# A change to a kernel

A Trainium2 kernel in raw Bass. Each change is traced through the code before it is run; then its result is given, and at the end why.

## The inputs

From the reference program:

~~~python
kernel_name = 'mk_flamingo_gated_d4_seqx_r8_96be85'
~~~

The reference program's inputs, by name, type and shape:

~~~text
x: float32 [4, 256, 256]
ctx_1024: float32 [4, 256, 128]
g_xattn: float32 [4]
g_ffn: float32 [4]
L0_xattn_Wq: float32 [128, 128]
L0_xattn_bq: float32 [128]
L0_xattn_Wk: float32 [128, 128]
L0_xattn_bk: float32 [128]
L0_ffn_gate_w: float32 [64, 256]
L0_ffn_w_gate: float32 [64, 256, 128]
L0_ffn_w_up: float32 [64, 256, 128]
L0_ffn_w_down: float32 [64, 128, 256]
L1_xattn_in_proj_w: float32 [256, 128]
L1_xattn_conv_w: float32 [256, 4]
L1_xattn_conv_b: float32 [256]
L1_xattn_x_proj_w: float32 [40, 256]
L1_xattn_dt_proj_w: float32 [256, 8]
L1_xattn_dt_proj_b: float32 [256]
L1_xattn_A_log: float32 [256, 16]
L1_xattn_D: float32 [256]
L1_ffn_A: float32 [64, 16, 256]
L1_ffn_B: float32 [64, 256, 16]
L1_ffn_W: float32 [256, 256]
L1_ffn_bias: float32 [256]
L2_xattn_Wq: float32 [256, 2048]
L2_xattn_Wk: float32 [128, 2048]
L2_xattn_Wv: float32 [128, 2048]
L2_xattn_Wo: float32 [2048, 256]
L2_xattn_gq: float32 [128]
L2_xattn_gk: float32 [128]
L2_ffn_Wr: float32 [8, 256]
L2_ffn_Wg: float32 [8, 176, 256]
L2_ffn_Wu: float32 [8, 176, 256]
L2_ffn_Wd: float32 [8, 256, 176]
L2_ffn_Wsg: float32 [352, 256]
L2_ffn_Wsu: float32 [352, 256]
L2_ffn_Wsd: float32 [256, 352]
L3_xattn_in_proj_w: float32 [256, 128]
L3_xattn_conv_w: float32 [256, 1, 4]
L3_xattn_conv_b: float32 [256]
L3_xattn_x_proj_w: float32 [40, 256]
L3_xattn_dt_proj_w: float32 [256, 8]
L3_xattn_dt_proj_b: float32 [256]
L3_xattn_A_log: float32 [256, 16]
L3_xattn_D: float32 [256]
L3_ffn_gate_w: float32 [32, 256]
L3_ffn_Wg: float32 [32, 256, 96]
L3_ffn_Wu: float32 [32, 256, 96]
L3_ffn_Wd: float32 [32, 96, 256]
L3_ffn_cWg: float32 [16, 256, 128]
L3_ffn_cWu: float32 [16, 256, 128]
L3_ffn_cWd: float32 [16, 128, 256]
~~~

## The kernel

This version passes the check below. Parts that the changes do not touch are left out, as marked.

~~~python
from contextlib import ExitStack
import concourse.bass as bass
from concourse import mybir
F32 = mybir.dt.float32
BF16 = mybir.dt.bfloat16
I32 = mybir.dt.int32
U32 = mybir.dt.uint32
ALU = mybir.AluOpType
ACT = mybir.ActivationFunctionType
AX_X = mybir.AxisListType.X
ds = bass.ds
P = 128
B, S, D = 4, 256, 256
C = 128
T = B * S
NT = T // P
HD = D // P
TPB = S // P
# ... lines 19 to 26 left out
        self.eng, self.sem, self.base, self.i, self.per, self.n = eng, sem, 0, None, 0, 0
# ... lines 28 to 41 left out
def flamingo_kernel(nc, A, out):
    with ExitStack() as ctx:
        def sb(name, shape, dt=F32):
            return ctx.enter_context(nc.sbuf_tensor(name, shape, dt))
        def sem(name):
            return ctx.enter_context(nc.semaphore(name))
        ctx.enter_context(nc.allow_non_contiguous_dma(reason="small parameters, loaded once"))
        bank = [ctx.enter_context(nc.psum_tensor(f"bank{i}", [P, HALF], F32)) for i in range(8)]
        x = sb("x", [P, NT, D])
        y = sb("y", [P, NT, D])
        yT = sb("yT", [P, HD, T])
        ctxT = sb("ctxT", [P, T])
        ident = sb("ident", [P, P])
# ... lines 55 to 97 left out
        def prep_sp(sp):
# ... lines 99 to 105 left out
            sp.dma_start(gates[:, 0, :], A["g_xattn"].rearrange("(a n) -> a n", a=1).to_broadcast([P, LAYERS])).then_inc(s_ld_g, 16)
            sp.dma_start(gates[:, 1, :], A["g_ffn"].rearrange("(a n) -> a n", a=1).to_broadcast([P, LAYERS])).then_inc(s_ld_g, 16)
# ... lines 108 to 162 left out
        def norm_dve(dve, k):
            for j in range(NT // 2):
                dve.wait_ge(s_rstd, NT // 2 * k + j + 1)
                for i in (2 * j, 2 * j + 1):
                    nc.vector.tensor_scalar(y[:, i, :], x[:, i, :], moments[:, i, 0:1], rstd[:, i:i + 1],
                                            ALU.subtract, ALU.mult).then_inc(s_y, 1)
# ... lines 169 to 190 left out
        def centered_dve(dve, rows):
# ... lines 192 to 194 left out
            nc.vector.tensor_scalar(rows, rows, moments[0:n, 0, 0:1], None, ALU.subtract).then_inc(s_center[0], 1)
# ... lines 196 to 222 left out
        DI, DS, DR, DC = 256, 16, 8, 4
        HC = DI // P
        NB = 4
        GB = DS // NB
# ... lines 227 to 272 left out
        s_ssm_B = [sem(f"s_ssm_B{r}") for r in range(2)]
        s_ssm_C = [sem(f"s_ssm_C{r}") for r in range(2)]
# ... lines 275 to 318 left out
        def ssm_in_pe(pe, m):
            if m:
                pe.wait_ge(s_ssm_y, B * HC)
                pe.wait_ge(s_f0_ye, PAIRS)
# ... lines 323 to 450 left out
        def ssm_row_sp(sp, m, b, g, k):
            dst, sems = ((ssm_B, s_ssm_B), (ssm_C, s_ssm_C))[k]
            src = bc_rows[m][ds(b, 1), k * DS + g * NB:k * DS + (g + 1) * NB, :].rearrange("a n l -> a (n l)")
            sp.dma_start(dst[:, g % 2, :], src.to_broadcast([P, NB * S])).then_inc(sems[g % 2], 16)
# ... lines 455 to 467 left out
        def ssm_in_product(dve, m, b, j):
            g, c = j // HC, j % HC
            q = m * GROUPS + b * GB * HC + j
            turns = (m * B + b) * (GB // 2) + g // 2
            dve.wait_ge(s_ssm_B[g % 2], turns * 16 + 16)
# ... lines 473 to 493 left out
        def ssm_hC(eng, ops, m, b, j):
            g = j // HC
            q = m * GROUPS + b * GB * HC + j
            turns = (m * B + b) * (GB // 2) + g // 2
            eng.wait_ge(s_ssm_h, q + 1)
            eng.wait_ge(s_ssm_C[g % 2], turns * 16 + 16)
            if not (isinstance(b, int) and b == 0 and j < 2):
                eng.wait_ge((s_ssm_sum, s_ssm_red)[m], b * GB * HC + (j - 1))
# ... lines 502 to 531 left out
        def ssm_out_dve(dve, m, b):
            for c in range(HC):
                dve.wait_ge(s_ssm_red, b * GB * HC + (GB - 1) * HC + c + 1)
                row = ssm_y[:, m, ds(b, 1), c, :].rearrange("p a l -> p (a l)")
                nc.vector.tensor_tensor(row, row, ssm_acc[:, c, :], ALU.add).then_inc(s_ssm_red_y, 1)
        def ssm_sum_dve(dve, m, b):
            dve.wait_ge(s_ssm_sum, m * GROUPS + (b + 1) * GB * HC)
            for c in range(HC):
                row = ssm_y[:, m, ds(b, 1), c, :].rearrange("p a l -> p (a l)")
                nc.vector.tensor_tensor(row, row, bank[6 + c][:, 0:S], ALU.add).then_inc(s_ssm_y, 1)
# ... lines 542 to 569 left out
        def gated_pe(pe, m, turned=None):
            for b in range(B):
# ... lines 572 to 574 left out
                for j in range(TPB):
                    for c in range(HC):
                        last = nc.tensor.transpose(bank[(b + 1) % 2][:, j * S + c * P:j * S + (c + 1) * P],
                                                   z_gate[:, TPB * b + c, j * P:(j + 1) * P], ident[:, :])
# ... lines 579 to 581 left out
        att_q = area(0, T)
        att_k = area(T, T)
        att_e = area(2 * T, 2, TPB, S)
        att_T = area(2 * T + 2 * TPB * S, 2, TPB, S)
# ... lines 586 to 598 left out
        def l0x_pe(pe):
# ... lines 600 to 611 left out
            logits = pair_logits(bank[2], E0, gwT)
# ... lines 613 to 640 left out
        def l0x_pe_turn(pe, b):
# ... lines 642 to 645 left out
            for j in range(TPB):
                for i in range(TPB):
                    last = nc.tensor.transpose(turned[:, j * S + i * P:j * S + (i + 1) * P],
                                               att_e[:, b % 2, i, j * P:(j + 1) * P], ident[:, :])
            last.then_inc(s_l0_attTp, 1)
        def l0x_pe_out(pe, b):
# ... lines 652 to 655 left out
            for i in range(TPB):
                for j in range(TPB):
                    last = nc.tensor.matmul(bank[b % 2][:, i * S:(i + 1) * S],
                                            yT[:, j, b * S + i * P:b * S + (i + 1) * P], att_T[:, b % 2, j, :],
# ... lines 660 to 693 left out
        def l0x_dve(dve):
# ... lines 695 to 703 left out
            def top(b):
# ... lines 705 to 707 left out
                nc.vector.tensor_reduce(att_top[:, b % 2, :], bank[2 + b % 2][:, :].rearrange("p (i n) -> p i n", i=TPB),
                                        AX_X, ALU.max, negate=True).then_inc(s_l0_top, 1)
# ... lines 710 to 729 left out
            nc.vector.scalar_tensor_tensor(out=rows, in0=bank[b % 2][:, :], scalar=tanh_g[:, 0, 0:1], in1=rows,
                                           op0=ALU.mult, op1=ALU.add).then_inc(s_l0_x, 1)
            norm_stats(dve, range(TPB * b, TPB * (b + 1)), s_l0_x, b + 1)
        E0, K0, CAP, F0 = 64, 8, 128, 128
        PAIRS = E0 // 2
        RING, WRING, TURN = 4, 8, 8
# ... lines 736 to 741 stand in the diff
        f0_left = area(at, NT, E0); at += NT * E0
        f0_eq = area(at, K0, E0); at += K0 * E0
        F0_W = at
        assert F0_W == F0_W_AT
        f0_wg = area(at, RING, 2, D); at += RING * 2 * D
        f0_wu = area(at, RING, 2, D); at += RING * 2 * D
        f0_wd = area(at, RING, 2, D); at += RING * 2 * D
        f0_xg = area(at, RING, 2, D); at += RING * 2 * D
# ... lines 750 to 753 left out
        f0_ye = area(at, RING, 2 * D); at += RING * 2 * D
        F0_END = at
        f0_more = area(F0_W, SUMS - 1, NT * D)
        f0_zero = f0_ye.rearrange("p r (i d) -> p (r i) d", d=D)
        r_rhs = f0_xg.rearrange("p r e d -> p (r e d)").rearrange("p (r k n) -> p r k n", r=2, k=K0)
        r_at = F0_W + 4 * RING * 2 * D
        r_oc = arena[:, r_at:r_at + 2 * K0 * CAP].rearrange("p (r k c) -> p r k c", r=2, k=K0)
        r_eq = arena[:, r_at + 2 * K0 * CAP:r_at + 2 * K0 * (CAP + E0)].rearrange("p (r k e) -> p r k e", r=2, k=K0)
        f0_mask = sb("f0_mask", [P, NT, E0], BF16)
        tri = sb("tri", [P, P], BF16)
        ones_b = sb("ones_b", [P, P], BF16)
        iota_e = sb("iota_e", [P, E0])
        iota_c = sb("iota_c", [P, CAP])
        token_1 = sb("token_1", [P, NT])
        slots = sb("slots", [P, E0], I32)
# ... lines 769 to 771 left out
        slot_w = sb("slot_w", [P, E0])
        put = sb("put", [P, E0], I32)
        slot_none = sb("slot_none", [P, E0])
# ... lines 775 to 791 left out
        f0_w_more = (x[:, :, :].rearrange("p (r e) d -> p r e d", e=2), y[:, :, :].rearrange("p (r e) d -> p r e d", e=2),
                     yT[:, :, :].rearrange("p h (r e d) -> p (h r) e d", r=2, e=2))
        def f0_weight(m, n):
            r = n % WRING
            return (f0_wg, f0_wu, f0_wd)[m][:, r] if r < RING else f0_w_more[m][:, r - RING]
        s_f0_xg = [sem(f"s_f0_xg{r}") for r in range(RING)]
# ... lines 798 to 805 left out
        s_f0_sum = [sem(f"s_f0_sum{a}") for a in range(SUMS)]
        def f0_added(eng, m):
            eng.wait_ge(s_f0_sum[m % SUMS], 16 * (m // SUMS + 1))
# ... lines 809 to 812 left out
        s_f0_more = [sem(f"s_f0_more{b}") for b in range(B)]
# ... lines 814 to 817 left out
        share, spent, f0_work = sum(cost) / PAIRS, 0.0, [[] for n in range(PAIRS)]
        for n in range(PAIRS):
            while todo and (spent + cost[0] / 2 <= share * (n + 1) or n == PAIRS - 1):
                if f0_work[n] and todo[0][0] == "group" and todo[0][2] == 0 and n < PAIRS - 1:
# ... lines 822 to 825 left out
        START = min(n for n in range(PAIRS) if f0_groups[n])
        def f0_const_pool(pool):
            nc.gpsimd.memset(f0_zero, 0.0).then_inc(s_f0_zero, 1)
            nc.gpsimd.iota(none_row[:, :], [[1, 1]], base=T + 1, channel_multiplier=1, allow_small_or_imprecise_dtypes=True)
            pool_link(nc.gpsimd.memset(tri[:, :], 1.0))
            nc.gpsimd.affine_select(out=tri[:, :], in_=tri[:, :], compare_op=ALU.is_gt, fill=0.0, base=0,
                                    pattern=[[1, P]], channel_multiplier=-1)
            nc.gpsimd.memset(ones_b[:, :], 1.0)
            nc.gpsimd.iota(iota_e[:, :], [[1, E0]], base=0, channel_multiplier=0, allow_small_or_imprecise_dtypes=True)
            nc.gpsimd.iota(iota_c[:, :], [[1, CAP]], base=0, channel_multiplier=0, allow_small_or_imprecise_dtypes=True)
            nc.gpsimd.iota(token_1[:, :], [[P, NT]], base=1, channel_multiplier=1,
                           allow_small_or_imprecise_dtypes=True).then_inc(s_f0_const, 1)
        def f0_weights_sp(sp):
            def load(n):
                for m, name in enumerate(("L0_ffn_w_gate", "L0_ffn_w_up", "L0_ffn_w_down")):
# ... lines 841 to 844 left out
                    sp.dma_start(f0_weight(m, n), src[:, ds(2 * n, 2), :]).then_inc(s_f0_w[n % WRING], 16)
            return load
        def f0_sp(sp):
            load = f0_weights_sp(sp)
            sp.wait_ge(s_f0_zero, 1)
            for rows in f0_sums[1:] + e_sums[1:]:
                sp.dma_start(rows[0:T, :].rearrange("(i p) d -> p i d", p=P), f0_zero).then_inc(s_f0_clear, 16)
            for rows in f0_sums + e_sums:
                sp.dma_start(rows[T:T + CAP, :], f0_zero[:, 0, :]).then_inc(s_f0_clear, 16)
            sp.wait_ge(s_l0_out, B)
            for n in range(RING):
                load(n)
            sp.wait_ge(s_l0_x, B)
            sp.dma_start(f0_sums[0][0:T, :].rearrange("(i p) d -> p i d", p=P), x[:, :, :]).then_inc(s_f0_init, 16)
            sp.wait_ge(s_y, 2 * NT)
            sp.dma_start(y_rows.rearrange("(i p) d -> p i d", p=P), y[:, :, :]).then_inc(s_f0_yrows, 16)
# ... lines 861 to 863 left out
            sp.dma_start(l1_bias[:, :], A["L1_ffn_bias"].rearrange("(a n) -> a n", a=1).to_broadcast([P, D])).then_inc(s_l1_ld, 16)
# ... lines 865 to 867 left out
            for n in range(RING, WRING):
# ... lines 869 to 874 left out
            for n in range(PAIRS):
                if n + WRING < PAIRS:
# ... lines 877 to 882 left out
                if n == PAIRS - 1:
                    sp.wait_ge(s_f0_d, PAIRS - WRING + 1)
# ... lines 885 to 889 left out
                for b, j in f0_groups[n]:
                    g = b * GB + j // HC + 2
                    if j % HC == HC - 1 and g < B * GB:
                        ssm_load_sp(sp, 0, g // GB, g % GB)
            for m in range(E0 - SUMS, E0):
                f0_added(sp, m)
            sp.wait_ge(s_f0_d, PAIRS)
            for b in range(B):
                tiles = slice(TPB * b, TPB * (b + 1))
                for a, rows in enumerate(f0_sums[0:2]):
                    dst = x if a == 0 else f0_more[:, a - 1, :].rearrange("p (i d) -> p i d", d=D)
                    sp.dma_start(dst[:, tiles, :], rows[0:T, :].rearrange("(i p) d -> p i d", p=P)[:, tiles, :]
                                 ).then_inc(s_f0_more[b], 16)
        def f0_pool(pool):
            pool.wait_ge(s_f0_slots, 1)
            pool.wait_ge(s_f0_yrows, 16)
            def gather(n):
                if n >= RING:
                    pool.wait_ge(s_f0_T, n - RING + 1)
                for e in range(2):
                    nc.gpsimd.indirect_dma_start(
                        out=f0_xg[:, n % RING, e, :], out_offset=None, in_=y_rows,
                        in_offset=bass.IndirectOffsetOnAxis(ap=slots[:, 2 * n + e:2 * n + e + 1], axis=0),
                        oob_is_err=True).then_inc(s_f0_xg[n % RING], 16)
            def scatter(n):
# ... lines 915 to 918 left out
                for e in range(2):
# ... lines 920 to 922 left out
                    nc.gpsimd.indirect_dma_start(
                        out=f0_sums[m % SUMS], out_offset=bass.IndirectOffsetOnAxis(ap=put[:, m:m + 1], axis=0),
                        in_=f0_ye[:, n % RING, e * D:(e + 1) * D], in_offset=None, oob_is_err=True, compute_op=ALU.add).then_inc(s_f0_sum[m % SUMS], 16)
# ... lines 926 to 931 left out
        def f0_pe(pe):
# ... lines 933 to 950 left out
            def turn(n, r, m, tn):
                pe.wait_ge(s_f0_xg[r], tn * 32 + 32)
# ... lines 953 to 1054 left out
        def f0_more_act(act):
            for m in range(E0 - SUMS, E0):
                f0_added(act, m)
            for b in range(B):
# ... lines 1059 to 1061 left out
                nc.scalar.dma_start(more[:, tiles, :], rows[:, tiles, :]).then_inc(s_f0_more[b], 16)
        def f0_dve(dve):
# ... lines 1064 to 1089 left out
            for i in range(NT):
                if i >= 2:
                    dve.wait_ge(s_f0_rhs, i - 1)
                nc.vector.tensor_tensor(r_eq[:, i % 2, :, :], iota_e[:, :].unsqueeze(1).to_broadcast([P, K0, E0]),
                                        f0_if[:, i, :].unsqueeze(2).to_broadcast([P, K0, E0]),
                                        ALU.is_equal).then_inc(s_f0_eq, 1)
# ... lines 1096 to 1102 left out
                nc.vector.tensor_tensor(r_oc[:, i % 2, :, :], iota_c[:, :].unsqueeze(1).to_broadcast([P, K0, CAP]),
                                        f0_pos[:, i, :].unsqueeze(2).to_broadcast([P, K0, CAP]),
                                        ALU.is_equal).then_inc(s_f0_oc, 1)
# ... lines 1106 to 1136 left out
            for b in range(B):
                dve.wait_ge(s_f0_more[b], 16 * SUMS)
# ... lines 1139 to 1270 left out
        def l1_dve(dve):
# ... lines 1272 to 1274 left out
            def choose(i):
# ... lines 1276 to 1291 left out
                V.tensor_reduce(l1_v[:, i % 2, :], l1_mv.rearrange("p (a r) -> p r a", r=R1), AX_X, ALU.add).then_inc(s_l1_v, 1)
# ... lines 1293 to 1327 left out
        H, HB = 16, 4
# ... lines 1329 to 1380 left out
        def x_sp(sp):
# ... lines 1382 to 1386 left out
            def load_k(g, r):
                sp.dma_start(x_wk[:, r, :], A["L2_xattn_Wk"][:, ds(g * P, P)]).then_inc(s_x_wk[r][0], 16)
            def load_q(g, r):
                sp.dma_start(x_wq[:, r, :].rearrange("p (h n) -> p h n", h=HD), wq[:, :, ds(g * P, P)]).then_inc(s_x_w[r], 16)
            def load_vo(g, r):
                sp.dma_start(x_wv[:, r, :], A["L2_xattn_Wv"][:, ds(g * P, P)]).then_inc(s_x_vo[r][0], 16)
                sp.dma_start(x_wo[:, r, :], A["L2_xattn_Wo"][ds(g * P, P), :]).then_inc(s_x_vo[r][0], 16)
# ... lines 1394 to 1418 left out
        def x_pe(pe):
# ... lines 1420 to 1430 left out
            def queries(g, r, n, turns):
                if n == 0:
                    pe.wait_ge(s_x_w[r], turns * 16 + 16)
# ... lines 1434 to 1440 left out
            def wv_turn(g, r, turns):
                after(pe, s_x_vo[r], turns * 32 + 32)
                after(pe, s_x_kTc, 2 * g - 1)
                nc.tensor.transpose(bank[0][:, 0:P], x_wv[:, r, :], ident[:, :]).then_inc(s_x_vT[0], 1)
# ... lines 1445 to 1465 left out
            def piece(i, k, b):
                h = i * HB + k
                r, turns = (k + 1) % 2, i * (HB // 2) + (k + 1) // 2
# ... lines 1469 to 1640 left out
        def x_dve(dve):
# ... lines 1642 to 1660 left out
            def add(s, b):
# ... lines 1662 to 1664 left out
                for t in range(TPB):
                    row = x[:, TPB * b + t, :]
# ... lines 1667 to 1760 left out
        g_idxf = sb("g_idxf", [P, NT, 8])
# ... lines 1762 to 1766 left out
        def wait(eng, signal, value):
            eng.wait_ge(signal[0], signal[1] + value)
# ... lines 1769 to 1846 left out
        def g_group(q):
            return divmod(q, GB * HC)
        def g_sp(sp):
# ... lines 1850 to 1862 left out
            def rows_load(m):
                r = m % 3
                for p0, p1, e in g_spans_of(m):
                    sp.dma_start(g_wbc[p0:p1, r, :], w_rows[e:e + 1, :].to_broadcast([p1 - p0, T])
# ... lines 1867 to 1881 left out
        def g_pe(pe):
# ... lines 1883 to 1886 left out
            def gate_up(t):
# ... lines 1888 to 1892 left out
                for w in range(2):
                    for h in range(HD):
                        at = (2 * w + h) * rows
                        last = nc.tensor.matmul(bank[2 * (t % 2) + w][0:rows, :], g_T[:, k % 3, at:at + rows],
                                                yT[:, h, n * HALF:(n + 1) * HALF], start=(h == 0), stop=(h == HD - 1))
# ... lines 1898 to 1909 left out
            for t in range(STEPS):
# ... lines 1911 to 1919 left out
                if t == SH - 1:
                    wait(pe, s_g_w, 1)
                    for q in range(2):
                        for i in range(4):
                            last = nc.tensor.transpose(bank[6 + q][0:E2, i * P:(i + 1) * P], g_w[:, 4 * q + i, :], ident[:, :])
# ... lines 1925 to 1948 left out
        def g_dve(dve):
# ... lines 1950 to 1954 left out
            dve_link(V.tensor_reduce(g_top[:, :], logits, AX_X, ALU.max))
            V.tensor_tensor(g_p[:, :, :], logits, g_top[:, :].unsqueeze(2).to_broadcast([P, NT, E2]),
                            ALU.subtract).then_inc(s_g_top[0], 1)
            ssm_out_dve(dve, 1, g_group(XG)[0] - 1)
            wait(dve, s_g_exp, 1)
            dve_link(V.tensor_reduce(g_sum[:, :], g_p[:, :, :], AX_X, ALU.add))
            dve_link(V.reciprocal(g_sum[:, :], g_sum[:, :]))
            dve_link(V.tensor_tensor(g_p[:, :, :], g_p[:, :, :], g_sum[:, :].unsqueeze(2).to_broadcast([P, NT, E2]), ALU.mult))
# ... lines 1963 to 1968 left out
            dve_link(V.tensor_copy(g_idxf[:, :, :], g_idx[:, :, :]))
            for i in range(NT):
                last = V.tensor_tensor(g_eq[:, i, :, :], iota_e[:, 0:E2].unsqueeze(1).to_broadcast([P, K2, E2]),
                                       g_idxf[:, i, 0:K2].unsqueeze(2).to_broadcast([P, K2, E2]), ALU.is_equal)
# ... lines 1973 to 2004 left out
                    b, j = g_group(q)
                    if what == "scan" and j == HC - 1 and b > g_group(XG)[0]:
                        ssm_out_dve(dve, 1, b - 1)
                if t == g_last + 2:
                    ssm_out_dve(dve, 1, B - 1)
            add(0)
# ... lines 2011 to 2018 stand in the diff
            "p (e h n) -> p e h n", e=E3, h=HD); at += E3 * HD * 2 * F3
        e_cw = arena[:, at:at + E3S * HD * 2 * F3S].rearrange("p (e h n) -> p e h n", e=E3S, h=HD); at += E3S * HD * 2 * F3S
        e_wd = area(at, E3, D); at += E3 * D
        e_cwd = area(at, E3S, D); at += E3S * D
        assert at <= ARENA
# ... lines 2024 to 2029 stand in the diff
        e_h = scan_y[:, 10 * D:12 * D].rearrange("p (r n) -> p r n", r=2)
        e_hT = scan_y[:, 12 * D:14 * D].rearrange("p (r n) -> p r n", r=2)
        e_ye = ctxT[:, :].rearrange("p (r n) -> p r n", r=4)
        e_eq = yT[:, 0, :].rearrange("p (i k e) -> p i k e", i=NT, k=K3)
        e_eq2 = yT[:, 1, :].rearrange("p (i k e) -> p i k e", i=NT, k=K3)
        e_cmp = yT[:, :, :].rearrange("p h n -> p (h n)").rearrange("p (t e) -> p t e", e=E3)
        e_mask = f0_mask[:, :, 0:E3]
        e_p = sb("e_p", [P, NT, E3])
        e_sig = sb("e_sig", [P, NT, E3])
        e_pos = sb("e_pos", [P, NT, E3])
        e_top = sb("e_top", [P, NT])
        e_sum = sb("e_sum", [P, NT])
        e_wk = sb("e_wk", [P, NT, K3])
        e_wsum = sb("e_wsum", [P, NT])
        e_locf = sb("e_locf", [P, NT, K3])
        e_loc = sb("e_loc", [P, NT, K3], I32)
        e_low = sb("e_low", [P, NT, K3], I32)
        e_tot = sb("e_tot", [P, E3])
        e_ge = sb("e_ge", [P, E3, NT])
        e_tiles = sb("e_tiles", [P, E3])
        e_cum = sb("e_cum", [P, E3])
        e_tabm = e_sig[:, 0, :]
# ... lines 2052 to 2057 stand in the diff
        s_e_pad = sem("s_e_pad")
        s_e_logit, s_e_top, s_e_exp, s_e_mask, s_e_rank = (
            (s, 1) for s in (s_f0_logit, s_f0_top, s_f0_exp, s_f0_mask, s_f0_rank))
        s_e_yrows, s_e_slots = (s_f0_yrows, 16), (s_f0_slots, 2)
        s_e_init = (s_f0_init, 16)
# ... lines 2063 to 2078 stand in the diff
        def e_load_sp(sp, dst, n, name, first, last):
            for w, kind in enumerate("gu"):
                src = A["L3_ffn_" + name + kind].rearrange("e (h p) i -> p h e i", p=P)
                for h in range(HD):
                    sp.dma_start(dst[:, first:last, h, w * n:(w + 1) * n], src[:, h, first:last, :]).then_inc(s_e_ld[0], 16)
        def e_early_sp(sp):
            sp.wait_ge(s_ssm_red_y, B * HC)
            sp.dma_start(e_wd[0:F3, :, :], A["L3_ffn_Wd"].rearrange("e i n -> i e n")).then_inc(s_e_ld[0], 16)
            sp.dma_start(e_cwd, A["L3_ffn_cWd"].rearrange("e i n -> i e n")).then_inc(s_e_ld[0], 16)
            e_load_sp(sp, e_cw, F3S, "cW", E_EARLY, E3S)
        def e_sp(sp):
            wait(sp, s_g_x, 4)
            e_load_sp(sp, e_w, F3, "W", 0, E3)
            e_load_sp(sp, e_cw, F3S, "cW", 0, E_EARLY)
            sp.wait_ge(s_z_x, 2 * B)
# ... lines 2094 to 2099 stand in the diff
                tiles = slice(TPB * b, TPB * (b + 1))
                for dst, rows in ((x, e_sums[0]), (e_more, e_sums[1])):
                    sp.dma_start(dst[:, tiles, :], rows[0:T, :].rearrange("(i p) d -> p i d", p=P)[:, tiles, :]
                                 ).then_inc(s_e_more[b][0], 16)
        def e_pool(pool):
            norm_pool(pool, 7)
            wait(pool, s_e_slots, 1)
            wait(pool, s_e_yrows, 16)
            def scatter(t):
                wait(pool, s_e_ye, t + 1)
                if t >= 2:
                    wait(pool, s_e_st[(t - 2) % 4], 16 * ((t - 2) // 4 + 1))
                if t == 0:
                    wait(pool, s_e_init, 16)
                nc.gpsimd.indirect_dma_start(
                    out=e_sums[t % 2], out_offset=bass.IndirectOffsetOnAxis(ap=put[:, t:t + 1], axis=0),
# ... lines 2116 to 2128 stand in the diff
            logits = pair_logits(bank[2], E3, e_gwT)
            def rows_turn(b):
                pe.wait_ge(s_z_x, B + b + 1)
                rows_turn_pe(pe, b, 5, (3, 4))
                if b:
                    rows_logits(b - 1)
# ... lines 2135 to 2140 left out
            logits.last.then_inc(s_e_logit[0], 1)
            wait(pe, s_e_mask, 1)
            for j in range(NT):
                nc.tensor.matmul(bank[4][:, 0:E3], ones_b[:, :], e_mask[:, j, :], start=(j == 0), stop=(j == NT - 1))
            for i in range(NT):
                for j in range(i + 1):
# ... lines 2147 to 2160 stand in the diff
            for t in range(RUN + 2):
                step(t, t % XR, t // XR)
        def static(t):
            return isinstance(t, int)
# ... lines 2165 to 2175 stand in the diff
            read = {}
            def experts(t, k):
                if k not in read:
                    e = pe.value_load(e_tab[0:1, ds(t, 1)], min_val=0, max_val=E3 - 1)
                    read[k] = e, e // GROUP3
                return read[k]
            def gate_up(t, r, k):
# ... lines 2183 to 2187 left out
                for src, which, dst in ((e_w, e, to[:, :, 0:F3]), (e_cw, c, to[:, :, P:2 * P])):
                    for h in range(HD):
                        last = nc.tensor.matmul(dst, e_xgT[:, r, h * P:(h + 1) * P],
                                                src[:, ds(which, 1), h, :].rearrange("p a (w n) -> p (a w) n", w=2),
                                                start=(h == 0), stop=(h == HD - 1))
                last.then_inc(s_e_gu[0], 1)
            def h_turn(t, r):
# ... lines 2195 to 2197 left out
                for w in range(2):
                    last = nc.tensor.transpose(bank[4 + r % 2][:, w * P:(w + 1) * P], e_h[:, r % 2, w * P:(w + 1) * P], ident[:, :])
                last.then_inc(s_e_Ht[0], 1)
            def down(t, r, k):
# ... lines 2202 to 2205 left out
                nc.tensor.matmul(bank[6 + r % 2][:, 0:D], e_hT[0:F3, r % 2, 0:P],
                                 e_wd[0:F3, ds(e, 1), :].rearrange("p a n -> p (a n)"), start=True, stop=False)
                nc.tensor.matmul(bank[6 + r % 2][:, 0:D], e_hT[:, r % 2, P:2 * P],
                                 e_cwd[:, ds(c, 1), :].rearrange("p a n -> p (a n)"), start=False, stop=True
# ... lines 2210 to 2212 left out
            wait(pe, s_e_tab, 1)
# ... lines 2214 to 2216 left out
            def step(t, k, turns):
                if k == 0:
                    read.clear()
                if not (static(t) and t + 1 >= RUN):
                    turn(t + 1, (k + 1) % XR, turns + (k + 1) // XR)
                if not (static(t) and t >= RUN):
                    gate_up(t, k % 4, k)
                if not (static(t) and not 0 <= t - 1 < RUN):
# ... lines 2225 to 2228 left out
        def e_act(act):
# ... lines 2230 to 2232 left out
            nc.scalar.activation(e_sig[:, :, :], e_pos[:, :, :], ACT.Exp, scale=-1.0).then_inc(s_e_exp[0], 1)
            act.wait_ge(s_e_new, 1)
            nc.scalar.activation(e_p[:, :, :], e_p[:, :, :], ACT.Exp).then_inc(s_e_exp[0], 1)
            for i in range(NT):
                wait(act, s_e_ot, i + 1)
                if i >= 2:
                    wait(act, s_e_place, i - 1)
                nc.scalar.activation(e_rhs[:, i % 2, :, 0:TILES], e_ot[:, i % 2, :, :], ACT.Copy, scale=token_1[:, i:i + 1])
                for k in range(K3):
                    last = nc.scalar.activation(e_rhs[:, i % 2, k, TILES:2 * TILES], e_ot[:, i % 2, k, :], ACT.Copy,
# ... lines 2243 to 2247 left out
            def xgT_copy(t, r):
                wait(act, s_e_T, t + 1)
# ... lines 2250 to 2263 left out
            def step(t, k, turns):
                if not (static(t) and t + 1 >= RUN):
                    xgT_copy(t + 1, (k + 1) % 4)
                if not (static(t) and t >= RUN):
                    silu(t, k % 4)
                if not (static(t) and not 0 <= t - 1 < RUN):
                    hT_copy(t - 1, (k - 1) % 4)
            e_steps(step)
        def e_dve(dve):
# ... lines 2273 to 2276 left out
            V.tensor_tensor(e_pos[:, :, :], bank[2][:, 0:NT * E3].rearrange("p (i e) -> p i e", i=NT),
                            rstd[:, :].unsqueeze(2).to_broadcast([P, NT, E3]), ALU.mult).then_inc(s_e_top[0], 1)
            wait(dve, s_e_top, 1)
            dve_link(V.tensor_reduce(e_top[:, :], e_pos[:, :, :], AX_X, ALU.max))
            V.tensor_tensor(e_p[:, :, :], e_pos[:, :, :], e_top[:, :].unsqueeze(2).to_broadcast([P, NT, E3]),
                            ALU.subtract).then_inc(s_e_new, 1)
            wait(dve, s_e_exp, 1)
            dve_link(V.tensor_scalar(e_sig[:, :, :], e_sig[:, :, :], 1.0, None, ALU.add))
            dve_link(V.reciprocal(e_sig[:, :, :], e_sig[:, :, :]))
            for i in range(NT):
                last = V.max(g_best[:, i, :], e_sig[:, i, :])
            dve_link(last)
            for i in range(NT):
                last = V.max_index(g_idx[:, i, :], g_best[:, i, :], e_sig[:, i, :])
            dve_link(last)
            dve_link(V.tensor_copy(g_idxf[:, :, :], g_idx[:, :, :]))
            dve_link(V.tensor_tensor(e_eq, iota_e[:, 0:E3].unsqueeze(1).unsqueeze(1).to_broadcast([P, NT, K3, E3]),
                                     g_idxf[:, :, 0:K3].unsqueeze(3).to_broadcast([P, NT, K3, E3]), ALU.is_equal))
            dve_link(V.tensor_tensor(e_eq2[:, :, 0:2, :], e_eq[:, :, 0:2, :], e_eq[:, :, 2:4, :], ALU.add))
            V.tensor_tensor(e_mask, e_eq2[:, :, 0, :], e_eq2[:, :, 1, :], ALU.add).then_inc(s_e_mask[0], 1)
            wait(dve, s_e_exp, 2)
            wait(dve, s_e_mask, 1)
            dve_link(V.tensor_tensor(e_eq2, e_eq, e_p[:, :, :].unsqueeze(2).to_broadcast([P, NT, K3, E3]), ALU.mult))
            dve_link(V.tensor_reduce(e_wk[:, :, :], e_eq2, AX_X, ALU.add))
            dve_link(V.tensor_reduce(e_wsum[:, :], e_wk[:, :, :], AX_X, ALU.add))
            dve_link(V.reciprocal(e_wsum[:, :], e_wsum[:, :]))
# ... lines 2303 to 2318 stand in the diff
            dve_link(V.tensor_reduce(e_locf[:, :, :], e_eq2, AX_X, ALU.add))
            dve_link(V.tensor_copy(e_loc[:, :, :], e_locf[:, :, :]))
            dve_link(V.tensor_scalar(e_low[:, :, :], e_loc[:, :, :], P - 1, None, ALU.bitwise_and))
# ... lines 2322 to 2327 stand in the diff
            for i in range(NT):
                if i >= 2:
# ... lines 2330 to 2342 stand in the diff
                                   op0=ALU.add, op1=ALU.add)
            dve_link(V.tensor_copy(slot_w[:, :], bank[5][:, TILES:2 * TILES]))
            dve.sem_inc(s_e_slots[0], 1)
            def mult(t, r):
                wait(dve, s_e_sg, t + 1)
                if not (static(t) and t < 2):
                    wait(dve, s_e_Ht, t - 1)
                V.tensor_tensor(e_h[:, r % 2, :], e_sg[:, r % 2, :], bank[2 + r % 2][:, 2 * P:4 * P], ALU.mult).then_inc(s_e_mul[0], 1)
            def evict(t, r, turns):
                wait(dve, s_e_d, t + 1)
                if not (static(t) and t < 4):
                    wait(dve, s_e_st[r], turns * 16)
                V.tensor_scalar(e_ye[:, r, :], bank[6 + r % 2][:, 0:D], slot_w[:, ds(t, 1)], None, ALU.mult).then_inc(s_e_ye[0], 1)
            def step(t, k, turns):
                if not (static(t) and t >= RUN):
                    mult(t, k % 4)
                if not (static(t) and t < 2):
                    evict(t - 2, (k - 2) % 4, turns * (XR // 4) + (k - 2) // 4)
            e_steps(step)
            for b in range(B):
                wait(dve, s_e_more[b], 32)
# ... lines 2364 to 2373 left out
        dve_link, pool_link, act_link = Link(nc.vector, s_dve), Link(nc.gpsimd, s_pool), Link(nc.scalar, s_act)
# ... lines 2375 to 2445 left out
def kernel(**inputs):
# ... lines 2447 to 2452 left out
    for name in inputs:
        a = _np.ascontiguousarray(inputs[name])
        arrays[f"in_{name}_dram"] = a
        args[name] = nc.dram_tensor(f"in_{name}_dram", a.shape, _mybir.dt.from_np(a.dtype), kind="ExternalInput").ap()
    outs = []
    for i, (shape, dtype) in enumerate(_OUTS):
        dt = _mybir.dt.from_np(_np.dtype(dtype))
        outs.append(nc.dram_tensor(f"out_{i}_dram", shape, dt, kind="ExternalOutput").ap())
# ... lines 2461 to 2463 left out
~~~

## The check

Each version is built for the chip and then run in the instruction-level simulator with its race detector on. The run must end, and the outputs must be finite and agree with the reference within bounds. A version can fail by a data race, a semaphore race, a deadlock, NaN or inf, wrong values, a read of memory that it has not written, or a refusal by the build. The simulator fills memory that was never written with NaN and refuses most reads of bytes that still belong to an earlier tile.

## Change 1, to the kernel above

~~~diff
--- before.py
+++ after.py
@@ -736,6 +736,7 @@
         y_rows = nc.dram_tensor("y_rows", [T, D], F32, kind="Internal").ap()
         SUMS = 3
         f0_sums = [nc.dram_tensor(f"f0_sums{e}", [T + CAP, D], F32, kind="Internal").ap() for e in range(SUMS)]
+        e_sorted = nc.dram_tensor("e_sorted", [4 * T, D], F32, kind="Internal").ap()
         e_sums = [nc.dram_tensor(f"e_sums{e}", [T + CAP, D], F32, kind="Internal").ap() for e in range(2)]
         at = 0
         f0_prob = area(at, NT, E0); at += NT * E0
@@ -2011,8 +2012,9 @@
             add(1)
         E3, F3, K3, GROUP3 = 32, 96, 4, 2
         E3S, F3S, SMALL = E3 // GROUP3, 128, 0.05
-        TILES = T * K3 // P + E3
-        RUN = (T * K3 - E3) // P + E3
+        FULL = T * K3 // P
+        TILES = FULL + E3
+        RUN = TILES - 1
         assert TILES == E0 and F3S == P and RUN < TILES
         at = 0
         e_w = arena[:, at:at + E3 * HD * 2 * F3].rearrange(
@@ -2024,6 +2026,7 @@
         e_more = area(0, NT, D)
         XR = 8
         e_xg = y
+        e_new = yT[:, :, :].rearrange("p h n -> p (h n)").rearrange("p (t d) -> p t d", d=D)
         scan_y = ssm_y[:, :, :, :, :].rearrange("p m b c l -> p (m b c l)")
         e_xgT = scan_y[:, 4 * D:8 * D].rearrange("p (r n) -> p r n", r=4)
         e_sg = scan_y[:, 8 * D:10 * D].rearrange("p (r n) -> p r n", r=2)
@@ -2052,6 +2055,10 @@
         e_tabc = e_wsum[:, 0:1]
         e_base = sb("e_base", [P, E3])
         e_tab = sb("e_tab", [1, TILES], I32)
+        e_tile = sb("e_tile", [1, TILES], I32)
+        e_tabf = e_sig[0:1, :, :].rearrange("p i e -> p (i e)")[:, 0:TILES]
+        e_ends = e_locf[:, :, :].rearrange("p i k -> p (i k)")
+        e_endi = e_low[:, :, :].rearrange("p i k -> p (i k)")
         s_e_new = sem("s_e_new")
         s_e_tab_ready = sem("s_e_tab")
         s_center, s_e_tab = (s_e_tab_ready, 0), (s_e_tab_ready, 2)
@@ -2063,16 +2070,20 @@
         s_e_ot, s_e_rhs, s_e_oc, s_e_place = (s_f0_eq, NT), (s_f0_rhs, NT), (s_f0_oc, NT), (s_f0_place, NT)
         e_lowf = sb("e_lowf", [P, NT, K3])
         e_hif = sb("e_hif", [P, NT, K3])
+        e_step = sb("e_step", [P, NT, K3])
+        e_tt = scan_y[:, 11 * D:11 * D + 2 * K3 * FULL].rearrange("p (r k t) -> p r k t", r=2, k=K3)
         e_oc = scan_y[:, 0:2 * K3 * P].rearrange("p (r k c) -> p r k c", r=2, k=K3)
         e_ot = scan_y[:, 4 * D:4 * D + 2 * K3 * E0].rearrange("p (r k t) -> p r k t", r=2, k=K3)
-        e_rhs = scan_y[:, 6 * D:6 * D + 4 * K3 * E0].rearrange("p (r k t) -> p r k t", r=2, k=K3)
-        s_e_xg = [(s, 2 * 16 * PAIRS // RING) for s in s_f0_xg] + [(sem(f"s_e_xg{r}"), 0) for r in range(4, XR)]
+        e_rhs = scan_y[:, 6 * D:6 * D + 2 * K3 * (2 * TILES + FULL)].rearrange("p (r k t) -> p r k t", r=2, k=K3)
+        s_e_sort = [(s, 2 * 16 * PAIRS // RING) for s in s_f0_xg]
+        s_e_xg = [(s, 16 * B * GB) for s in s_ssm_B + s_ssm_C] + [(sem(f"s_e_xg{r}"), 0) for r in range(4, XR)]
         s_e_T, s_e_xgT, s_e_gu, s_e_sg, s_e_mul, s_e_Ht, s_e_d, s_e_ye = (
             (s, PAIRS) for s in (s_f0_T, s_f0_xgT, s_f0_gu, s_f0_sg, s_f0_h, s_f0_act, s_f0_d, s_f0_ye))
         s_e_hTc = (s_x_O, H * B)
         s_e_st = [(sem(f"s_e_st{r}"), 0) for r in range(4)]
         s_e_ld = (s_x_w[0], 16 * H // 2)
-        s_e_more = [(s, 16 * SUMS) for s in s_f0_more]
+        s_e_kept = [(s, 16 * SUMS) for s in s_f0_more]
+        s_e_more = [(s, 16 * SUMS + 16 * FULL // 4) for s in s_f0_more]
         s_e_x = (s_f0_x, B)
         EL = 14
         E_EARLY = -(-(SSM_AT - E3 * HD * 2 * F3) // (HD * 2 * F3S))
@@ -2094,6 +2105,23 @@
             sp.dma_start(e_sums[0][0:T, :].rearrange("(i p) d -> p i d", p=P), x[:, :, :]).then_inc(s_e_init[0], 16)
             sp.wait_ge(s_y, 8 * NT)
             sp.dma_start(y_rows.rearrange("(i p) d -> p i d", p=P), y[:, :, :]).then_inc(s_e_yrows[0], 16)
+            rows = e_sorted.rearrange("(t p) d -> t p d", p=P)
+            def keep(t):
+                wait(sp, s_e_sort[t % RING], 16 * (t // RING + 1))
+                sp.dma_start(rows[t, :, :], e_new[:, t % XR, :]).then_inc(s_e_kept[t % 4][0], 16)
+            keep(0)
+            keep(1)
+            wait(sp, s_e_tab, 2)
+            wait(sp, s_e_kept[0], 16)
+            for t in range(1, RUN):
+                if t + 1 < FULL:
+                    keep(t + 1)
+                if t < FULL:
+                    wait(sp, s_e_kept[t % 4], 16 * (t // 4 + 1))
+                if t >= XR:
+                    wait(sp, s_e_T, t - XR + 1)
+                of = sp.value_load(e_tile[0:1, t:t + 1], min_val=0, max_val=FULL - 1)
+                sp.dma_start(e_xg[:, t % XR, :], rows[ds(of, 1), :, :].rearrange("a p d -> p (a d)")).then_inc(s_e_xg[t % XR][0], 16)
             for r in range(4):
                 wait(sp, s_e_st[r], 16 * len(range(r, RUN, 4)))
             for b in range(B):
@@ -2116,13 +2144,15 @@
                     in_=e_ye[:, t % 4, :], in_offset=None, oob_is_err=True, compute_op=ALU.add).then_inc(s_e_st[t % 4][0], 16)
             LATE = XR + 3
             for t in range(RUN + LATE):
-                if t < RUN:
+                if t < FULL:
+                    if t >= RING:
+                        wait(pool, s_e_sort[t % RING], 16 * (t // RING))
                     if t >= XR:
-                        wait(pool, s_e_T, t - XR + 1)
+                        wait(pool, s_e_kept[t % 4], 16 * ((t - XR) // 4 + 1))
                     nc.gpsimd.indirect_dma_start(
-                        out=e_xg[:, t % XR, :], out_offset=None, in_=y_rows,
+                        out=e_new[:, t % XR, :], out_offset=None, in_=y_rows,
                         in_offset=bass.IndirectOffsetOnAxis(ap=slots[:, t:t + 1], axis=0),
-                        oob_is_err=True).then_inc(s_e_xg[t % XR][0], 16)
+                        oob_is_err=True).then_inc(s_e_sort[t % RING][0], 16)
                 if t >= LATE:
                     scatter(t - LATE)
         def e_route_pe(pe):
@@ -2147,14 +2177,15 @@
                     last = nc.tensor.matmul(bank[3][:, i * E3:(i + 1) * E3], tri[:, :] if j == i else ones_b[:, :],
                                             e_mask[:, j, :], start=(j == 0), stop=(j == i))
             last.then_inc(s_e_rank[0], 1)
-            wait(pe, s_e_mask, 2)
-            nc.tensor.matmul(bank[4][0:1, E3:E3 + TILES], e_tabc[0:TILES, :], ident[0:TILES, 0:TILES],
-                             start=True, stop=True).then_inc(s_e_rank[0], 1)
             for i in range(NT):
+                if i == 4:
+                    wait(pe, s_e_mask, 2)
+                    nc.tensor.matmul(bank[4][0:1, E3:E3 + TILES], e_tabc[0:TILES, :], ident[0:TILES, 0:TILES],
+                                     start=True, stop=True).then_inc(s_e_rank[0], 1)
                 wait(pe, s_e_rhs, i + 1)
                 wait(pe, s_e_oc, i + 1)
                 for k in range(K3):
-                    last = nc.tensor.matmul(bank[5][:, 0:2 * TILES], e_oc[:, i % 2, k, :], e_rhs[:, i % 2, k, :],
+                    last = nc.tensor.matmul(bank[5][:, 0:2 * TILES + FULL], e_oc[:, i % 2, k, :], e_rhs[:, i % 2, k, :],
                                             start=(i == 0 and k == 0), stop=(i == NT - 1 and k == K3 - 1))
                 last.then_inc(s_e_place[0], 1)
         def e_steps(step):
@@ -2165,11 +2196,16 @@
         def e_pe(pe):
             e_route_pe(pe)
             def turn(t, r, turns):
-                wait(pe, s_e_xg[r], turns * 16 + 16)
+                if t:
+                    wait(pe, s_e_xg[r], (turns + (r > 0)) * 16)
+                    rows = e_xg[:, r, :]
+                else:
+                    wait(pe, s_e_sort[0], 16)
+                    rows = e_new[:, 0, :]
                 if not (static(t) and t < 2):
                     wait(pe, s_e_xgT, t - 1)
                 for h in range(HD):
-                    last = nc.tensor.transpose(bank[t_bank(r)][:, h * P:(h + 1) * P], e_xg[:, r, h * P:(h + 1) * P], ident[:, :])
+                    last = nc.tensor.transpose(bank[t_bank(r)][:, h * P:(h + 1) * P], rows[:, h * P:(h + 1) * P], ident[:, :])
                 last.then_inc(s_e_T[0], 1)
             def t_bank(r):
                 return r % 2
@@ -2303,16 +2339,10 @@
             dve_link(V.scalar_tensor_tensor(out=e_wk[:, :, :], in0=e_wk[:, :, :], scalar=tanh_g[:, 1, 3:4],
                                             in1=e_wsum[:, :].unsqueeze(2).to_broadcast([P, NT, K3]), op0=ALU.mult, op1=ALU.mult))
             wait(dve, s_e_rank, 1)
-            dve_link(V.tensor_scalar(e_tot[:, :], bank[4][:, 0:E3], 1.0 / P, None, ALU.mult))
-            dve_link(V.tensor_tensor(e_ge[:, :, :], e_tot[:, :].unsqueeze(2).to_broadcast([P, E3, NT]),
-                                     iota_e[:, 0:NT].unsqueeze(1).to_broadcast([P, E3, NT]), ALU.is_gt))
             V.memset(e_base[:, :], 1.0)
-            dve_link(V.tensor_reduce(e_tiles[:, :], e_ge[:, :, :], AX_X, ALU.add))
-            dve_link(V.tensor_tensor_scan(e_cum[:, :], e_base[:, :], e_tiles[:, :], 0.0, ALU.mult, ALU.add))
-            dve_link(V.tensor_scalar(e_tabm[:, :], e_cum[:, :], token_1[:, 0:1], None, ALU.is_lt))
-            V.tensor_reduce(e_tabc[:, :], e_tabm[:, :], AX_X, ALU.add).then_inc(s_e_mask[0], 1)
-            dve_link(V.tensor_tensor(e_base[:, :], e_cum[:, :], e_tiles[:, :], ALU.subtract))
-            dve_link(V.tensor_scalar(e_base[:, :], e_base[:, :], float(P), None, ALU.mult))
+            dve_link(V.tensor_copy(e_tot[:, :], bank[4][:, 0:E3]))
+            dve_link(V.tensor_tensor_scan(e_cum[:, :], e_base[:, :], e_tot[:, :], 0.0, ALU.mult, ALU.add))
+            dve_link(V.tensor_tensor(e_base[:, :], e_cum[:, :], e_tot[:, :], ALU.subtract))
             dve_link(V.tensor_tensor(e_pos[:, :, :], bank[3][:, 0:NT * E3].rearrange("p (i e) -> p i e", i=NT),
                                      e_base[:, :].unsqueeze(1).to_broadcast([P, NT, E3]), ALU.add))
             dve_link(V.tensor_tensor(e_eq2, e_eq, e_pos[:, :, :].unsqueeze(2).to_broadcast([P, NT, K3, E3]), ALU.mult))
@@ -2322,6 +2352,20 @@
             dve_link(V.tensor_scalar(e_loc[:, :, :], e_loc[:, :, :], P.bit_length() - 1, None, ALU.logical_shift_right))
             V.tensor_copy(e_lowf[:, :, :], e_low[:, :, :])
             dve_link(V.tensor_copy(e_hif[:, :, :], e_loc[:, :, :]))
+            dve_link(V.tensor_tensor(e_step[:, :, :], e_hif[:, :, :], g_idxf[:, :, 0:K3], ALU.add))
+            def expert_ends():
+                dve_link(V.tensor_copy(e_endi, e_cum[:, :]))
+                dve_link(V.tensor_scalar(e_endi, e_endi, P.bit_length() - 1, None, ALU.logical_shift_right))
+                dve_link(V.tensor_copy(e_ends, e_endi))
+                dve_link(V.scalar_tensor_tensor(out=e_ends, in0=e_ends, scalar=1.0, in1=iota_e[:, 0:E3], op0=ALU.add, op1=ALU.add))
+                dve_link(V.tensor_scalar(e_tabm[:, :], e_ends, token_1[:, 0:1], None, ALU.is_lt))
+                V.tensor_reduce(e_tabc[:, :], e_tabm[:, :], AX_X, ALU.add).then_inc(s_e_mask[0], 1)
+            def step_tables():
+                wait(dve, s_e_rank, 2)
+                row = bank[4][0:1, E3:E3 + TILES]
+                dve_link(V.tensor_tensor(e_tabf, iota_e[0:1, 0:TILES], row, ALU.subtract))
+                V.tensor_scalar(e_tab[:, :], row, float(E3 - 1), None, ALU.min).then_inc(s_e_tab[0], 1)
+                V.tensor_scalar(e_tile[:, :], e_tabf, float(FULL - 1), None, ALU.min).then_inc(s_e_tab[0], 1)
             for b in (2, 3):
                 last = V.memset(bank[b][:, :].rearrange("p (w n) -> p w n", w=2)[:, :, F3:P], 0.0)
             last.then_inc(s_e_pad, 1)
@@ -2330,13 +2374,19 @@
                     wait(dve, s_e_rhs, i - 1)
                     wait(dve, s_e_place, i - 1)
                 V.tensor_tensor(e_ot[:, i % 2, :, :], iota_e[:, 0:TILES].unsqueeze(1).to_broadcast([P, K3, TILES]),
-                                e_hif[:, i, :].unsqueeze(2).to_broadcast([P, K3, TILES]), ALU.is_equal).then_inc(s_e_ot[0], 1)
+                                e_step[:, i, :].unsqueeze(2).to_broadcast([P, K3, TILES]), ALU.is_equal).then_inc(s_e_ot[0], 1)
+                dve_link(V.tensor_tensor(e_tt[:, i % 2, :, :], iota_e[:, 0:FULL].unsqueeze(1).to_broadcast([P, K3, FULL]),
+                                         e_hif[:, i, :].unsqueeze(2).to_broadcast([P, K3, FULL]), ALU.is_equal))
+                V.tensor_scalar(e_rhs[:, i % 2, :, 2 * TILES:2 * TILES + FULL], e_tt[:, i % 2, :, :], token_1[:, i:i + 1], None,
+                                ALU.mult)
                 V.tensor_tensor(e_oc[:, i % 2, :, :], iota_c[:, :].unsqueeze(1).to_broadcast([P, K3, P]),
                                 e_lowf[:, i, :].unsqueeze(2).to_broadcast([P, K3, P]), ALU.is_equal).then_inc(s_e_oc[0], 1)
-            wait(dve, s_e_rank, 2)
-            V.tensor_scalar(e_tab[:, :], bank[4][0:1, E3:E3 + TILES], float(E3 - 1), None, ALU.min).then_inc(s_e_tab[0], 1)
+                if i == 1:
+                    expert_ends()
+                if i == 5:
+                    step_tables()
             wait(dve, s_e_place, NT)
-            dve_link(V.tensor_scalar(slots[:, :], bank[5][:, 0:TILES], 1.0, 0.0, ALU.subtract, ALU.max))
+            dve_link(V.tensor_scalar(slots[:, 0:FULL], bank[5][:, 2 * TILES:2 * TILES + FULL], 1.0, 0.0, ALU.subtract, ALU.max))
             dve.sem_inc(s_e_slots[0], 1)
             dve_link(V.tensor_scalar(slot_none[:, :], bank[5][:, 0:TILES], 0.0, none_row[:, 0:1], ALU.is_equal, ALU.mult))
             V.scalar_tensor_tensor(out=put[:, :], in0=bank[5][:, 0:TILES], scalar=-1.0, in1=slot_none[:, :],
~~~

### Trace

1. The diff in order.
 - DRAM `e_sorted [4096, 256]` is added.
 - `FULL = 32`, `TILES = 64`, `RUN = 63` (the old expression gave 31 + 32 = 63 too).
 - `e_new` is a view of `yT`, 8 slots of 256 columns.
 - `e_tile`, `e_tabf`, `e_ends`, `e_endi` and `e_step` are added.
 - `e_tt` is placed at scan_y 11D, and `e_rhs` widens to 160 columns.
 - `s_e_sort` takes over the four `s_f0_xg` semaphores; `s_e_xg` moves to `s_ssm_B`/`s_ssm_C` plus four own ones. `s_e_kept` is new, and the base of `s_e_more` rises.
 - SP gains the `keep` loop and the `e_xg` loads.
 - Pool gathers 32 tiles into `e_new`.
 - PE moves the table matmul to i == 4, widens the bank 5 product, and makes `turn(0)` read `e_new`.
 - DVE computes unpadded positions, `e_step`, `expert_ends`, `step_tables`, and `slots` from bank 5 columns 128:160.

2. Is the step arithmetic right? Sorted position = exclusive cumulative count + rank; hi = pos >> 7; step = hi + expert. Expert e+1 first runs at step (cum_e >> 7) + e + 1. The table counts experts with `(cum>>7) + 1 + e < token_1`, and `token_1` is t + 1 on partition t. That is (cum>>7) + e + 1 <= t, the same boundary. At t = 63 the last expert gives 32 + 1 + 31 = 64, not below 64, so the count is at most 31. Tile = t - expert, clamped to 31. Weights and `put` for foreign lanes come from zero columns of bank 5, so those lanes are scaled by 0 and sent to spare rows. The values agree.

3. Do the scan_y areas collide? scan_y has 2·4·2·256 = 4096 columns. `e_oc` is 0:1024, `e_ot` 1024:1536, `e_rhs` 1536 + 2·4·160 = 2816, `e_tt` 2816:3072. `e_h` at 2560:3072 overlaps the tail, but its writer `mult` follows `wait(dve, s_e_place, NT)`, after PE's last `e_rhs` read. Closed.

4. Is the DVE third of `e_rhs` ready for PE, and safe to rewrite? DVE writes it before `e_oc`, whose increment PE waits for (`wait(pe, s_e_oc, i + 1)`); the strict FIFO of the Vector queue puts it earlier. The rewrite at i >= 2 waits `s_e_place` i - 1. The bank 5 product uses 160 of 512 fp32 columns.

5. Can the table exchange deadlock? DVE raises the second `s_e_mask` after i = 1. PE needs it at i = 4. DVE at i = 5 needs place 4, which PE trips 0..3 supply; `step_tables` then needs rank 2, which PE raises at i = 4 before waiting for rhs and oc 5. No cycle. Bank 4 is written by PE only after `e_tot` was read, since `s_e_mask` 2 follows that read. `h_turn` comes after `wait(pe, s_e_tab, 1)`, whose increment rides on the instruction reading the row, so bank 4 is not contested.

6. Are the aliased tables safe? `e_endi` overwrites `e_low` after `e_lowf` was copied; the linked `e_hif` follows that copy. `e_tabf` overwrites `e_tabm` after the reduce that PE's rank 2 depends on. `e_tile` reads `e_tabf` after a link. SP waits `s_e_tab` 2, so both tables are written. The operands are legal: one PSUM input each, int shifts on int tiles.

7. Semaphore bases. `s_ssm_B[r]` and `s_ssm_C[r]` each receive B·GB increments of 16 over two layers, matching `16 * B * GB`. `turn` at t = 8, r = 0 waits (1 + 0)·16, the first load into slot 0; at t = 1 it waits (0 + 1)·16; at t = 62, r = 6, turns 7, it waits 128 = eight loads (6, 14, ..., 62). `s_e_kept` gets 8 increments per semaphore, matching `16 * FULL // 4`. `keep(t+4)` is issued only after kept t was awaited. Counts agree.

8. Is `e_sorted` written before it is read? At t the loop waits for kept t and the tile index is at most t; from t = 32 all are kept. The overwriting of `y` by `e_xg` follows the `y_rows` DMA, because `keep` waits on a gather that Pool issued after `s_e_yrows`. The first write to `e_new` follows `s_e_slots`, so the `e_eq`/`e_eq2` uses of `yT` are over. Closed.

9. What guards reuse of an `e_new` slot? Slot 0 is written by gather 0 and again by gather 8. Slot 0 has two readers: SP's `keep(0)` and PE's first turn, `rows = e_new[:, 0, :]`, transposed after `wait(pe, s_e_sort[0], 16)`. Before gather 8 Pool runs `wait(pool, s_e_sort[0], 32)`, meaning gathers 0 and 4 landed, and `wait(pool, s_e_kept[0], 16)`, meaning `keep(0)` landed. Neither mentions PE.

10. Could another route carry PE's read to Pool? The removed line was `wait(pool, s_e_T, t - XR + 1)`, which at t = 8 waited for the first transpose. Scatter, whose `s_e_ye` chain would imply it, starts at t = LATE = 11, after gather 8. Pool's earlier waits are slots, yrows, sort and kept. SP's `keep(0)` waits only for sort 0, and its `s_e_T` wait appears at loop t = 8, not before `keep(0)`. DVE's `s_e_slots` follows PE's placement, but PE's turn 0 follows gather 0 and so follows `s_e_slots`. No path leads from the transpose to gather 8.

11. Does timing hide it? PE would usually transpose soon after gather 0, while Pool still issues gathers 1 to 7 and waits on `keep(0)`. The values would then be right. The two accesses, a DMA write and a PE read of the same `yT` bytes, still have no order. For the other slots, gather t + 8 waits for `keep(t)`, the only reader, so only slot 0 is exposed.

12. Forecast: layout, counts and tables hold. The fault met first is the unordered pair PE `turn(0)` on `e_new[:, 0, :]` against Pool's gather 8 into the same slot. A race detector should report it whatever the schedule; a detector that looks only at overlap in time could miss it.

Verdict before the run: it fails with a data race (chance of passing: 20 in 100).

### Result

The version failed with a data race.

~~~text
RaceCondition: Single-core race (core 0)
WRITE(yT) without proper synchronization with prior op READ(yT) which is PE instruction #2674, but this WRITE is only synchronized with PE instructions through #2673. The current op is SDMA packets on SWDGE queue 0 (qPoolDynamic) engines 0,1,2,3,4,5,6,7,8,9,10,11,12,13,14,15 (#136 on engine 0).
Prior Instruction I-13667 :  PE Matmult wait:S[s_f0_xg0]>=272 out=[dt.float32@bank0_set:[[512, 128], [1, 128]]] in=[dt.float32@ident_set:[[128, 128], [1, 128]], dt.float32@yT_set:[[2048, 128], [1, 128]]] start_tensor_calc=True stop_tensor_calc=True is_transpose=True tile_size=(128, 128) tile_position=(0, 0) 
Current Instruction I-2742 :  PL DMACopy out=[dt.float32@yT_set:[[2048, 128], [1, 256]]] in=[dt.float32@y_rows_set:[[256, 1024], [1, 256]], dt.int32@slots_set+8:[[64, 128], [1, 1]], R[Pool_last_index_2740]] queue=qPoolDynamic mode=Copy oob_is_err=True cce_op=AluOpType.bypass single_packet=False ant_dge_precooked=False  update:S[s_f0_xg0]+=16
~~~

## Trying a fix

Steps 9 and 10 found this: READ #2674, waiting `s_f0_xg0` >= 272 (256 + 16), is `turn(0)`'s first transpose; WRITE I-2742 through `slots+8` is gather 8. Pool must await `s_e_T` 1 there; other slots have only `keep` as reader.

~~~diff
--- before.py
+++ after.py
@@ -2150,4 +2150,6 @@
                     if t >= XR:
                         wait(pool, s_e_kept[t % 4], 16 * ((t - XR) // 4 + 1))
+                    if t == XR:
+                        wait(pool, s_e_T, 1)
                     nc.gpsimd.indirect_dma_start(
                         out=e_new[:, t % XR, :], out_offset=None, in_=y_rows,
~~~

The `s_e_T` increment rides on the last transpose of `turn(0)`, so gather 8 then follows both reads of slot 0. `turn(0)` needs the tables and gather 0, both earlier than gather 8, and nothing else that PE waits for before it depends on gather 8, so the wait closes no cycle. No count or space changes. The remaining risk is a fault behind the first one, in the `keep` loop, the `e_xg` loads or the final `s_e_more` waits, whose printed counts agree. Chance of passing: 85 in 100.

The patched version passed the check.

The run confirms that `wait(pool, s_e_T, 1)` at `t == XR` orders gather 8 after PE's reads, and that the check met no second fault; the patched version was not run on a chip. The patch cures the fault. The wait stands in Pool's program, so it holds back gather 8 and also gathers 9 to 11, which Pool issues before `scatter(0)`; from `scatter(0)` on, the `s_e_ye` wait already puts Pool behind `turn(0)`. The direct read of `e_new` and the 32 unpadded gathers stay.

## Why change 1 failed

The rule comes from the code and the message: each reader of a slot must be ordered before its rewrite. While Pool filled `e_xg`, the removed `wait(pool, s_e_T, t - XR + 1)` kept it behind PE. One added wait suffices, because the increment that it counts sits on the second transpose and the Trainium skill's TensorE page says matmuls complete in program order.

On a chip the late transpose could read the new rows; the Trainium skill's architecture page calls unsynchronized access a real hazard. How often it would happen was not run.

The trace in hindsight. Steps 9 and 10 decided it: the slot's second reader, then the search for any path from PE back to gather 8. Both hold. Step 7's total for the `s_ssm_B` and `s_ssm_C` bases rests partly on left-out load calls, though 16·16 = 256 agrees with the printed constant. The result settles step 12's doubt whether the detector needs overlap in time: it reported missing synchronization. The patched version differs from the failing one only by the conditional wait, so the bases, aliases and table exchange that steps 3 to 8 examined met no objection in the simulator.

To carry over. When a buffer's reuse wait is moved from one consumer's semaphore to another's, list every reader of each slot, including a special first trip, and check that the rewrite is ordered after each.
